# A change to a kernel

A Trainium2 kernel in raw Bass. Each change is traced through the code before it is run; then its result is given, and at the end why.

## The inputs

From the reference program:

~~~python
kernel_name = 'mk_xattn_ffn_d4_seqx_r8_16f22b'
~~~

The reference program's inputs, by name, type and shape:

~~~text
x: float32 [32, 128, 128]
ctx_1024: float32 [32, 128, 128]
mask_BxS2_ff1: float32 [32, 128]
mask_1x1xSxS2_bk0: bool [1, 1, 128, 128]
L0_xattn_Wq: float32 [128, 128]
L0_xattn_bq: float32 [128]
L0_xattn_Wk: float32 [128, 128]
L0_xattn_bk: float32 [128]
L0_xattn_Wv: float32 [128, 128]
L0_xattn_bv: float32 [128]
L0_xattn_Wo: float32 [128, 128]
L0_xattn_bo: float32 [128]
L0_ffn_gate_W: float32 [8, 128]
L0_ffn_expert_W: float32 [8, 128, 128]
L0_ffn_out_W: float32 [128, 128]
L1_xattn_wq: float32 [128, 128]
L1_xattn_wk: float32 [128, 128]
L1_xattn_wv: float32 [128, 128]
L1_xattn_ln_gamma: float32 [128]
L1_xattn_ln_beta: float32 [128]
L1_xattn_dense_w: float32 [128, 128]
L1_xattn_dense_b: float32 [128]
L1_ffn_Wg: float32 [8, 128]
L1_ffn_W1: float32 [8, 128, 512]
L1_ffn_b1: float32 [8, 512]
L1_ffn_W2: float32 [8, 512, 128]
L1_ffn_b2: float32 [8, 128]
L2_xattn_W_q: float32 [128, 128]
L2_xattn_b_q: float32 [128]
L2_xattn_W_k: float32 [128, 128]
L2_xattn_b_k: float32 [128]
L2_xattn_W_v: float32 [128, 128]
L2_xattn_b_v: float32 [128]
L2_xattn_W_o: float32 [128, 128]
L2_xattn_b_o: float32 [128]
L2_ffn_centroid: float32 [8, 128]
L2_ffn_Wg: float32 [8, 128, 342]
L2_ffn_bg: float32 [8, 342]
L2_ffn_W1: float32 [8, 128, 342]
L2_ffn_b1: float32 [8, 342]
L2_ffn_W2: float32 [8, 342, 128]
L2_ffn_b2: float32 [8, 128]
L3_xattn_Wq: float32 [1024, 128]
L3_xattn_bq: float32 [1024]
L3_xattn_Wk: float32 [1024, 128]
L3_xattn_bk: float32 [1024]
L3_xattn_Wv: float32 [1024, 128]
L3_xattn_bv: float32 [1024]
L3_xattn_Wo: float32 [128, 1024]
L3_xattn_bo: float32 [128]
L3_ffn_gate_w: float32 [8, 128]
L3_ffn_We: float32 [8, 128, 128]
~~~

## The kernel

This version passes the check below. Parts that the changes do not touch are left out, as marked.

~~~python
from contextlib import ExitStack
import concourse.bass as bass
from concourse import mybir
F32 = mybir.dt.float32
BF16 = mybir.dt.bfloat16
U8 = mybir.dt.uint8
I32 = mybir.dt.int32
ALU = mybir.AluOpType
ACT = mybir.ActivationFunctionType
AX = mybir.AxisListType
P = 128
B = 32
G = 4
NG = B // G
W = G * P
H = 16
DH = P // H
E = 8
# ... lines 19 to 27 left out
    def take(self, shape, dtype=F32):
        n = 1
        for s in shape:
            n *= s
        words = n if dtype == F32 else (n + 1) // 2
        words = (words + 15) // 16 * 16
        piece = self.tensor[:, self.at:self.at + words]
        self.at += words
        assert self.at <= self.words, self.at
        return self.shaped(piece, shape, n, dtype)
# ... lines 38 to 50 left out
def program(nc, t, out):
    ctx = ExitStack()
    with ctx:
# ... lines 54 to 58 left out
        mean = sb("mean", [P, B])
        var_eps = sb("var_eps", [P, B])
        rstd = sb("rstd", [P, B])
        ident = sb("ident", [P, P])
# ... lines 63 to 72 left out
        gates = {l: sb(f"gate{l}", [P, E]) for l in range(4)}
# ... lines 74 to 82 left out
        arena = Arena(sb("arena", [P, ARENA]), ARENA)
        pair = ctx.enter_context(nc.psum_tensor("pair", [P, 1024], F32))
        quad = ctx.enter_context(nc.psum_tensor("quad", [P, 2048], F32))
        single = [ctx.enter_context(nc.psum_tensor(f"single{i}", [P, 512], F32))[:] for i in range(2)]
        bank = [pair[:, 0:512], pair[:, 512:1024]] + [quad[:, 512 * i:512 * i + 512] for i in range(4)] + single
# ... lines 88 to 92 left out
        fw_in = {l: sem(f"fw_in{l}") for l in range(4)}
# ... lines 94 to 114 left out
        def mask_banks(pe, banks, masks):
            for r in range(2):
                rows = slice(64 * r, 64 * r + 64)
# ... lines 118 to 127 left out
        def load_sync(sp):
# ... lines 129 to 151 left out
            sp.dma_start(outw0[:], t["outw0"]).then_inc(fw_in[0], 16)
            sp.dma_start(gates[1][:], t["gate1"]).then_inc(fw_in[1], 16)
            sp.dma_start(wide[:, 0:4096], t["w1_1"]).then_inc(fw_in[1], 16)
            sp.dma_start(wide[:, 4096:8192], t["w2_1"]).then_inc(fw_in[1], 16)
            sp.dma_start(gates[2][:], t["gate2"]).then_inc(fw_in[0], 16)
            sp.dma_start(gates[3][:], t["gate3"]).then_inc(fw_in[3], 16)
            sp.dma_start(we3, t["we3"]).then_inc(fw_in[3], 16)
# ... lines 159 to 209 left out
        def rstd_of(pool, first):
            return pool.tensor_tensor(rstd[:, ds(first, G)], var_eps[:, ds(first, G)], neg_half[:], ALU.pow)
# ... lines 212 to 218 left out
        def first_rstd(pool, g):
            pool.wait_ge(setup_v, g + 1)
            rstd_of(pool, g * G).then_inc(setup_r, 1)
# ... lines 222 to 238 left out
        UNIT = 2 * G
        by_tile = nc.dram_tensor("tokens_by_expert", [E * REGION + E * P, ROW], F32).ap()
        done = nc.dram_tensor("outputs_by_choice", [2 * B * P, P], F32).ap()
# ... lines 242 to 249 left out
        d2, z2, key, sel1, sel2, sel, pos = (arena.hold([UNIT, E]) for _ in range(7))
# ... lines 251 to 336 left out
        def small_heads(l, phase):
# ... lines 338 to 350 left out
            ctxT = [arena.take([W]) for _ in range(2)]
            xn = [arena.take([G, P]) for _ in range(2)]
            xb = [arena.take([G, P]) for _ in range(2)]
            attnT = [arena.take([G, P]) for _ in range(2)]
            xnT = arena.take([W])
# ... lines 356 to 375 left out
            def load_ctx(sp, g):
                if g >= 2:
                    sp.wait_ge(s["v_mm"], g - 1)
                sp.dma_start(ctxT[g % 2], t["ctxT"][:, g * W:(g + 1) * W]).then_inc(s[f"ctx_in{g % 2}"], 16)
# ... lines 380 to 397 left out
            def tensor(pe):
                def turn_rows(g):
                    pe.wait_ge(s["xr_ready"], g + 1)
                    pe.wait_ge(s["k_evac"], min(g + 4, NG))
                    pe.wait_ge(s["x_done"], g + 1)
                    for j in range(G):
                        mm = pe.transpose(M[:, j * P:(j + 1) * P], xr[:, g * G + j, 0:P], ident[:])
                    mm.then_inc(s["rt_ready"], 1)
                def logits(g):
                    pe.wait_ge(s["rt_copied"], g + 1)
                    for j in range(G):
                        mm = pe.matmul(lg_part[:, j * E:(j + 1) * E], xrT[:, j * P:(j + 1) * P], gates[2][:],
                                       start=True, stop=True)
                    return mm
# ... lines 412 to 414 left out
                def turn(g):
                    pe.wait_ge(s["xn_ready"], g + 1)
                    if g >= 2:
                        pe.wait_ge(s["x_done"], g - 2)
                    elif g == 1:
                        pe.wait_ge(s["xnT_ready"], 1)
                    for j in range(G):
                        mm = pe.transpose(M[:, j * P:(j + 1) * P], xn[g % 2][:, j, :], ident[:])
                    mm.then_inc(s["tr_ready"], 1)
                def project_k(g, to):
                    pe.wait_ge(s[f"ctx_in{g % 2}"], 16 * (g // 2 + 1))
                    if g >= 2:
                        pe.wait_ge(s["xnT_ready"], g + 1)
                    pe.matmul(to, wk[:], ctxT[g % 2], start=True, stop=True).then_inc(s["k_ready"], 1)
                def project_q(g, to):
                    pe.wait_ge(s["xnT_ready"], g + 1)
# ... lines 431 to 434 left out
                    pe.matmul(to, wq[:], xnT, start=True, stop=True).then_inc(s["q_ready"], 1)
# ... lines 436 to 453 left out
                def scores(m, p):
# ... lines 455 to 458 left out
                    for r in range(2):
                        rows = strip(2 * p + r)
# ... lines 461 to 566 left out
            def scalar(act):
# ... lines 568 to 573 left out
                def evac_turn(g):
                    act.wait_ge(s["tr_ready"], g + 1)
                    if g >= 1:
                        act.wait_ge(s["q_ready"], g)
                    act.activation(xnT, M[:], ACT.Copy).then_inc(s["xnT_ready"], 1)
# ... lines 579 to 582 left out
                def evac_v(g, src):
# ... lines 584 to 586 left out
                    act.activation(diagonal(values[g % 2]),
                                   src.rearrange("p (c a e) -> p c a e", a=4, e=DH), ACT.Copy).then_inc(s["v_evac"], 1)
                def evac_rows(g):
                    act.wait_ge(s["rt_ready"], g + 1)
                    act.activation(xrT, M[:], ACT.Copy).then_inc(s["rt_copied"], 1)
                def turned_max(m):
                    act.wait_ge(s["mt_ready"], m + 1)
                    act.activation(mts[m % 2], O[:, 256:320].bitcast(BF16), ACT.Copy).then_inc(s["mts_ready"], 1)
# ... lines 595 to 597 left out
                act.activation(vcol, ident[:], ACT.Identity, bias=acol[l][:, 3:4], scale=0.0).then_inc(s["vcol_ready"], 1)
                if l == 2:
                    act.activation(cT2, gates[2][:], ACT.Square).then_inc(s["c_squared"], 1)
# ... lines 601 to 628 left out
            def vector(dve):
                def normed(g):
                    if l == 0:
                        dve.wait_ge(setup_r, g + 1)
                    if g >= 2:
                        dve.wait_ge(s["tr_ready"], g - 1)
                    for j in range(G):
                        n = g * G + j
                        mm = dve.tensor_scalar(xn[g % 2][:, j, :], x[:, n, :], mean[:, n:n + 1], rstd[:, n:n + 1],
                                               ALU.subtract, ALU.mult)
                    mm.then_inc(s["xn_ready"], 1)
# ... lines 640 to 643 left out
                def split_max(m):
# ... lines 645 to 649 left out
                    dve.scalar_tensor_tensor(out=lanes[:, :, 4:8], in0=wide_mx, scalar=-1.0, in1=lanes[:, :, 0:4],
                                             op0=ALU.mult, op1=ALU.subtract).then_inc(s["mhl_ready"], 1)
# ... lines 652 to 663 left out
                def route(k, slot):
# ... lines 665 to 671 left out
                    else:
                        find_rows(dve, k).then_inc(s["rows_ready"], 1)
                def rows_normal(g):
                    dve.wait_ge(s["rstd_ready"], g + 1)
# ... lines 676 to 752 left out
            def gpsimd(pool):
# ... lines 754 to 805 left out
                else:
                    for n in range(N):
# ... lines 808 to 816 left out
                        if j == 3 and g >= 1:
                            pool.wait_ge(s["stats_ready"], g)
                            rstd_of(pool, (g - 1) * G).then_inc(s["rstd_ready"], 1)
                        if n >= 16:
                            pool.wait_ge(s["rows_ready"], (n - 16) // UNIT + 1)
# ... lines 822 to 831 left out
        def rank_below(dve, logits, cmp, cmp2, rank, below, n=G):
# ... lines 833 to 847 left out
        def narrow(l, phase):
# ... lines 849 to 856 left out
            xn = [arena.take([G, P]) for _ in range(2)]
            xnT = arena.take([NG, W])
            logits, z, z2, ez, key, sel, sel2 = (arena.take([B, E]) for _ in range(7))
# ... lines 860 to 869 left out
            lg_bank = bank[7][:, 0:B * E]
# ... lines 871 to 881 left out
            def tensor(pe):
                def turn(g):
                    pe.wait_ge(s["xn_ready"], g + 1)
                    for j in range(G):
                        mm = pe.transpose(bank[g % 2][:, j * P:(j + 1) * P], xn[g % 2][:, j, :], ident[:])
                    mm.then_inc(s["tr_ready"], 1)
                def logits_of(g):
                    pe.wait_ge(s["xnT_ready"], g + 1)
# ... lines 890 to 893 left out
                    mm.then_inc(s["logits_ready"], 1)
                pe.wait_ge(fw_in[l], 16 * fw_loads[l])
# ... lines 896 to 924 left out
            def scalar(act):
                if l == 0:
                    act.wait_ge(s["fold_ready"], 1)
                    act.activation(folded.rearrange("p e m -> p (e m)"), bank[4][:, 0:2 * P], ACT.Copy).then_inc(s["folded"], 1)
                for g in range(NG):
                    act.wait_ge(s["tr_ready"], g + 1)
                    act.activation(xnT[:, g, :], bank[g % 2], ACT.Copy).then_inc(s["xnT_ready"], 1)
                act.wait_ge(s["logits_copied"], 1)
                act.activation(ez, z, ACT.Exp).then_inc(s["exp_ready"], 1)
# ... lines 934 to 947 left out
            def vector(dve):
                def normed(g):
                    if g >= 2:
                        dve.wait_ge(s["tr_ready"], g - 1)
                    for j in range(G):
                        n = g * G + j
                        mm = dve.tensor_scalar(xn[g % 2][:, j, :], x[:, n, :], mean[:, n:n + 1], rstd[:, n:n + 1],
                                               ALU.subtract, ALU.mult)
                    mm.then_inc(s["xn_ready"], 1)
# ... lines 957 to 986 left out
                dve.wait_ge(s["logits_ready"], NG)
# ... lines 988 to 995 left out
                dve.wait_ge(s["exp_ready"], 1)
# ... lines 997 to 1044 left out
            def gpsimd(pool):
                if l == 0:
                    for g in range(NG):
                        pool.wait_ge(s["stats_ready"], g + 1)
                        rstd_of(pool, g * G)
# ... lines 1050 to 1058 left out
                barrier(pool, phase)
            return sync, tensor, scalar, vector, gpsimd
        def linear_attention(phase):
            RING = 5
            s = twin_sems("pipelines", (
# ... lines 1064 to 1069 stand in the diff
            EPS_K = EPS_1 = 1e-6
            LOADS = 4 + 3 + 2 + 1
            arena.restart()
            ctxT = [arena.take([W]) for _ in range(2)]
            xn, xnT = arena.take([G, P]), arena.take([W])
            proj = [[arena.take([G, P]) for _ in range(3)] for _ in range(2)]
            v_wide = [arena.take([G, KW]) for _ in range(2)]
            qT = [arena.take([W]) for _ in range(2)]
            kvx = [arena.take([G, KW]) for _ in range(2)]
            att = [arena.take([G, P]) for _ in range(2)]
            attT = arena.take([W])
# ... lines 1081 to 1087 left out
            bnx, aggx = arena.take([G, 6]), arena.take([G, 2])
            gb, gcol = arena.take([3, P]), arena.take([2])
            em, em2 = arena.take([B]), arena.take([B])
            block_mask = arena.take([KW])
            w = arena.take([4, P])
# ... lines 1093 to 1100 stand in the diff
                here = 0 <= i < NG
# ... lines 1102 to 1115 stand in the diff
                    pe.wait_ge(ring_free[b], n)
                return ring[b]
            def ring_read(eng, key):
                b, _, serial = place[key]
                eng.wait_ge(s["ring_ready"], serial)
                return ring[b]
            def ring_copied(eng, key):
                b, n, _ = place[key]
                eng.wait_ge(ring_free[b], n + 1)
            def emptied(key):
                return ring_free[place[key][0]]
# ... lines 1127 to 1130 left out
            def sync(sp):
# ... lines 1132 to 1139 left out
                for g in range(NG):
                    if g >= 2:
                        sp.wait_ge(s["proj_ready"], 3 * (g - 1))
                    sp.dma_start(ctxT[g % 2], t["ctxT"][:, g * W:(g + 1) * W]).then_inc(s[f"ctx_in{g % 2}"], 16)
                barrier(sp, phase)
            def tensor(pe):
                def turn(g):
                    pe.wait_ge(s["xn_ready"], g + 1)
                    dst = ring_take(pe, ("turn", g))
                    for j in range(G):
                        mm = pe.transpose(dst[:, j * P:(j + 1) * P], xn[:, j, :], ident[:])
                    mm.then_inc(s["ring_ready"], 1)
                def project(g):
                    pe.wait_ge(s[f"ctx_in{g % 2}"], 16 * (g // 2 + 1))
                    for i, (n, dst, src) in enumerate(((1, K, ctxT[g % 2]), (2, V, ctxT[g % 2]), (0, Q, xnT))):
                        if n == 0:
                            ring_copied(pe, ("turn", g))
                        if g >= 1:
                            pe.wait_ge(s["proj_free"], 3 * (g - 1) + i + 1)
                        for j in range(G):
                            mm = pe.matmul(dst[:, j * P:(j + 1) * P], src[:, j * P:(j + 1) * P], w[:, n, :],
                                           start=True, stop=True)
                        mm.then_inc(s["proj_ready"], 1)
                def turn_q(g):
                    pe.wait_ge(s["proj_free"], 3 * g + 3)
                    dst = ring_take(pe, ("q", g))
                    for j in range(G):
                        mm = pe.transpose(dst[:, j * P:(j + 1) * P], proj[g % 2][0][:, j, :], ident[:])
                    mm.then_inc(s["ring_ready"], 1)
                def keys_values(g):
                    pe.wait_ge(s["k_final"], g + 1)
                    pe.wait_ge(s["v_ready"], g + 1)
                    for c in range(2):
                        dst = ring_take(pe, ("kv", g, c))
                        for a in range(2):
                            mm = pe.matmul(dst[:, a * KW:(a + 1) * KW], proj[g % 2][1][:, 2 * c + a, :],
                                           v_wide[g % 2][:, 2 * c + a, :], start=True, stop=True)
                        mm.then_inc(s["ring_ready"], 1)
                def attend(g):
                    pe.wait_ge(s["qT_ready"], g + 1)
                    pe.wait_ge(s["kv_masked"], g + 1)
                    for c in range(2):
                        dst = ring_take(pe, ("att", g, c))
                        for a in range(2):
                            j = 2 * c + a
                            mm = pe.matmul(dst[:, a * KW:(a + 1) * KW], qT[g % 2][:, j * P:(j + 1) * P],
                                           kvx[g % 2][:, j, :], start=True, stop=True)
                        mm.then_inc(s["ring_ready"], 1)
                def lift(g, j):
                    if j == 0:
                        pe.wait_ge(s["att_normed"], g + 1)
                    for c in range(2):
                        dst = ring_take(pe, ("swap", g, j, c))
                        for e in range(4):
                            mm = pe.transpose(dst[0:H, e * P:(e + 1) * P],
                                              att[g % 2][:, j, :].rearrange("p (h e) -> p h e", h=H)[:, :, 4 * c + e],
                                              ident[:])
                        mm.then_inc(s["ring_ready"], 1)
                def regroup(g):
                    dst = ring_take(pe, ("attT", g))
                    for j in range(G):
                        for c in range(2):
                            ring_copied(pe, ("swap", g, j, c))
                        pe.nop(nofuse=True)
                        for k in range(DH):
                            mm = pe.transpose(dst[:, j * P + k * H:j * P + (k + 1) * H], swap[0:H, j, k, :],
                                              ident[0:H, 0:H])
                    mm.then_inc(s["ring_ready"], 1)
                def output(g):
                    dst = ring_take(pe, ("y", g))
                    pe.matmul(dst, ones[0:1, :], gb[0:1, 2, :].unsqueeze(1).broadcast_to([1, G, P]),
                              start=True, stop=False, skip_group_check=True)
                    ring_copied(pe, ("attT", g))
                    for j in range(G):
# ... lines 1214 to 1221 stand in the diff
                        lift(i - 1, 0)
                    if 0 <= i + 1 < NG:
                        if i + 1 == 0:
                            pe.wait_ge(ww_in, 16 * LOADS)
# ... lines 1226 to 1231 stand in the diff
                    if 0 <= i < NG:
# ... lines 1233 to 1238 stand in the diff
                        regroup(i - 1)
                barrier(pe, phase)
            def scalar(act):
                def keep_turn(g):
                    src = ring_read(act, ("turn", g))
                    if g >= 1:
                        act.wait_ge(s["proj_ready"], 3 * (g - 1) + 3)
                    act.activation(xnT, src, ACT.Copy).then_inc(emptied(("turn", g)), 1)
                def normed(g):
                    act.wait_ge(s["rs_ready"], g + 1)
                    for i, src in ((1, K), (2, V), (0, Q)):
                        for j in range(G):
                            c = i * G + j
                            mm = act.activation(proj[g % 2][i][:, j, :], src[:, j * P:(j + 1) * P], ACT.Identity,
                                                bias=nm[g % 2][:, c:c + 1], scale=rs[g % 2][:, c:c + 1])
                        mm.then_inc(s["proj_free"], 1)
                def keep_q(g):
                    src = ring_read(act, ("q", g))
                    act.activation(qT[g % 2], src, ACT.Relu, bias=gcol[:, 1:2], scale=gcol[:, 0:1]
                                   ).then_inc(emptied(("q", g)), 1)
                def keep_swap(g, j, c):
                    src = ring_read(act, ("swap", g, j, c))
                    act.activation(swapped(j, c), src[0:H, :].rearrange("p (e n) -> p e n", e=4), ACT.Copy
                                   ).then_inc(emptied(("swap", g, j, c)), 1)
                def keep_attT(g):
                    src = ring_read(act, ("attT", g))
# ... lines 1265 to 1270 stand in the diff
                    for j in range(G):
                        mm = act.activation(y[g % 2][:, j, :], src[:, j * P:(j + 1) * P], ACT.Identity,
# ... lines 1273 to 1279 stand in the diff
                        for j, c in ((0, 0), (0, 1), (1, 0)):
# ... lines 1281 to 1286 stand in the diff
                    if 0 <= i + 1 < NG:
                        normed(i + 1)
                    if 0 <= i - 1 < NG:
# ... lines 1290 to 1295 stand in the diff
                    if g >= 1:
                        ring_read(dve, ("turn", g - 1))
                    for j in range(G):
                        n = g * G + j
                        mm = dve.tensor_scalar(xn[:, j, :], x[:, n, :], mean[:, n:n + 1], rstd[:, n:n + 1],
                                               ALU.subtract, ALU.mult)
                    mm.then_inc(s["xn_ready"], 1)
                def moments(g):
                    for serial, (i, src) in enumerate(((1, K), (2, V), (0, Q))):
                        dve.wait_ge(s["proj_ready"], 3 * g + serial + 1)
# ... lines 1306 to 1316 left out
                def finish_q(g):
                    ring_copied(dve, ("q", g))
                    dve.tensor_scalar(qT[g % 2], qT[g % 2], EPS_K, None, ALU.add).then_inc(s["qT_ready"], 1)
                def keep_swap(g, j, c):
                    src = ring_read(dve, ("swap", g, j, c))
                    dve.tensor_copy(swapped(j, c), src[0:H, :].rearrange("p (e n) -> p e n", e=4)
                                    ).then_inc(emptied(("swap", g, j, c)), 1)
                def mask_kv(g):
                    for c in range(2):
                        src = ring_read(dve, ("kv", g, c))
                        dve.tensor_tensor(kvx[g % 2][:, 2 * c:2 * c + 2, :],
                                          src[:, 0:2 * KW].rearrange("p (a k) -> p a k", a=2),
                                          block_mask.unsqueeze(1).broadcast_to([P, 2, KW]), ALU.mult
                                          ).then_inc(emptied(("kv", g, c)), 1)
                    dve.drain().then_inc(s["kv_masked"], 1)
                def normalise(g):
                    views = []
                    for c in range(2):
                        src = ring_read(dve, ("att", g, c))
# ... lines 1336 to 1340 left out
                    for c in range(2):
# ... lines 1342 to 1346 left out
                        mm.then_inc(emptied(("att", g, c)), 1)
                    dve.drain().then_inc(s["att_normed"], 1)
                def moments_y(g):
                    src = ring_read(dve, ("y", g))
# ... lines 1351 to 1356 left out
                    dve.tensor_scalar(vey[g % 2], aggy[g % 2][:, :, 1], EPS_1, None, ALU.add
                                      ).then_inc(s["yvar_ready"], 1)
                def residual(g):
                    dve.wait_ge(s["yg_ready"], g + 1)
                    dve.wait_ge(s["xb_ready"], g + 1)
# ... lines 1362 to 1367 stand in the diff
                        finish_k(i)
                    if 0 <= i + 1 < NG:
                        moments(i + 1)
                    if 1 <= i + 3 < NG:
# ... lines 1372 to 1388 stand in the diff
                    pool.wait_ge(s["var_ready"], g + 1)
                    pool.tensor_tensor(rs[g % 2], ve[g % 2], half, ALU.pow)
                    pool.drain()
                    pool.tensor_tensor(nm[g % 2], agg[g % 2][:, :, 0], rs[g % 2], ALU.mult)
                    pool.drain()
                    pool.tensor_scalar(nm[g % 2], nm[g % 2], -1.0, None, ALU.mult).then_inc(s["rs_ready"], 1)
                def affine_k(g):
                    k = proj[g % 2][1]
                    pool.wait_ge(s["proj_free"], 3 * g + 1)
# ... lines 1398 to 1400 left out
                def affine_v(g):
                    v = proj[g % 2][2]
                    em_g, em2_g = (e[:, g * G:(g + 1) * G] for e in (em, em2))
                    pool.wait_ge(s["proj_free"], 3 * g + 2)
# ... lines 1405 to 1420 left out
                def affine_y(g):
                    ring_copied(pool, ("y", g))
# ... lines 1423 to 1442 left out
                for i in range(-2, NG + 3):
# ... lines 1444 to 1446 left out
                    if 0 <= i - 2 < NG:
                        scales_y(i - 2)
                    if 0 <= i + 1 < NG:
                        affine_v(i + 1)
                    if 0 <= i - 2 < NG:
# ... lines 1452 to 1465 stand in the diff
            K, F = 64, 512
# ... lines 1467 to 1473 stand in the diff
            work = arena.take([2, P])
            best = arena.take([2, E])
            sel, selT = arena.take([2, P]), arena.take([2, P])
            slot = arena.take([B, E])
            iota = arena.take([K])
# ... lines 1479 to 1488 left out
            lg_bank = bank[2][:, 0:B * E]
            w1 = wide[:, 0:E * F].rearrange("p (e f) -> p e f", e=E)
            w2 = wide[:, E * F:2 * E * F].rearrange("p (e b m) -> p e b m", e=E, b=FB)
            def sync(sp):
                sp.dma_start(b1c, t["b1_1"]).then_inc(fw_in[1], 16)
                for e in range(E):
                    row = t["b2_1"][e].rearrange("(a n) -> a n", a=1)
# ... lines 1496 to 1506 stand in the diff
                        if not first:
                            pe.wait_ge(s["x_done"], g)
                    if not (first and j == 0):
                        pe.wait_ge(s["ga_evac"], G * g + j)
                    pe.matmul(bank[0][:], xn[u][:, j, :], onehot[j % 2].rearrange("p e k -> p (e k)"),
                              start=True, stop=True).then_inc(s["ga_ready"], 1)
                    pe.wait_ge(s["pg_ready"], G * g + j + 1)
                    if not (first and j == 0):
                        pe.wait_ge(s["pt_evac"], G * g + j)
                    for k in range(E // 2):
                        mm = pe.transpose(bank[1][:, k * P:(k + 1) * P],
# ... lines 1518 to 1533 stand in the diff
                                      gate_of[:, 16 * k:16 * k + 16, :].rearrange("p b e -> p (b e)"), ident[:])
                mm.then_inc(s["gT_ready"], 1)
                pe.wait_ge(s["sel_ready"], 1)
                for k in range(2):
                    mm = pe.transpose(bank[5][:, k * P:(k + 1) * P], sel[:, k, :], ident[:])
                mm.then_inc(s["selT_ready"], 1)
                pe.wait_ge(s["selT_copied"], 1)
                pe.matmul(bank[6][:, 0:2 * P], upper, selT.rearrange("p a k -> p (a k)"),
# ... lines 1542 to 1544 left out
                def first(g, u, e):
                    for f in range(FB):
                        pe.wait_ge(s["h_evac"], (E * g + e) * FB + f + 1)
                        pe.matmul(bank[2 + f][:, 0:G * K], w1[:, e, f * P:(f + 1) * P], exT[u][:, e, :],
                                  start=True, stop=True).then_inc(s["h_ready"], 1)
                def second(g, pair, batches):
# ... lines 1551 to 1553 left out
                    for j in batches:
                        for f in range(FB):
                            for r in range(2):
                                e = 2 * pair + r
                                mm = pe.matmul(bank[6 + pair % 2][K * r:K * r + K, j * P:(j + 1) * P],
# ... lines 1559 to 1562 left out
                def group(g, u, last):
# ... lines 1564 to 1582 left out
                    for j in range(G):
                        for k in range(E // 2):
                            mm = pe.matmul(bank[0][:, j * P:(j + 1) * P], weightedT[u][:, j, k, :], out2[:, k, j, :],
                                           start=(k == 0), stop=(k == E // 2 - 1), skip_group_check=True)
                    mm.then_inc(s["y_ready"], 1)
# ... lines 1588 to 1596 stand in the diff
                def prep(g, u, j):
                    act.wait_ge(s["ga_ready"], G * g + j + 1)
                    act.activation(exT[u][:, :, j * K:(j + 1) * K], bank[0][:].rearrange("p (e k) -> p e k", e=E),
                                   ACT.Copy).then_inc(s["ga_evac"], 1)
                    act.wait_ge(s["pt_ready"], G * g + j + 1)
                    act.activation(weightedT[u][:, j, :, :].rearrange("p e k -> p (e k)"), bank[1][:],
                                   ACT.Copy).then_inc(s["pt_evac"], 1)
# ... lines 1604 to 1606 left out
                def group(g, u, last):
                    for e in range(E):
                        for f in range(FB):
                            n = (E * g + e) * FB + f
                            act.wait_ge(s["h_ready"], n + 1)
                            act.activation(h1T[e % 4][:, f, :], bank[2 + f][:, 0:G * K], ACT.Gelu_apprx_tanh,
# ... lines 1613 to 1618 left out
                loop(act, group)
                barrier(act, phase)
            def vector(dve):
                def normed(g, u, done):
                    for j in range(G):
# ... lines 1624 to 1634 stand in the diff
                    return col.unsqueeze(2).broadcast_to([P, B, E])
                dve.tensor_reduce(top, lg, AX.X, ALU.max)
                dve.drain()
                dve.tensor_tensor(lg, lg, bc(top), ALU.subtract).then_inc(s["shifted_ready"], 1)
                dve.wait_ge(s["exp_ready"], 1)
# ... lines 1640 to 1643 left out
                dve.tensor_tensor(gate_of, gate_of, bc(total), ALU.mult).then_inc(s["gates_ready"], 1)
                dve.wait_ge(s["gT_ready"], 1)
                dve.tensor_copy(work.rearrange("p a k -> p (a k)"), bank[4][:, 0:2 * P])
# ... lines 1647 to 1656 left out
                dve.tensor_copy(selT.rearrange("p a k -> p (a k)"), bank[5][:, 0:2 * P]).then_inc(s["selT_copied"], 1)
                dve.wait_ge(s["pos_ready"], 1)
                flat = slot.rearrange("p b e -> p (b e)")
                dve.tensor_tensor(flat, bank[6][:, 0:2 * P], selT.rearrange("p a k -> p (a k)"), ALU.mult)
# ... lines 1661 to 1672 left out
                normed(0, 0, s["xg_ready"])
# ... lines 1674 to 1697 left out
            def gpsimd(pool):
# ... lines 1699 to 1704 left out
                pool.drain().then_inc(fw_in[1], 16)
# ... lines 1706 to 1724 left out
        def gated_experts(phase):
# ... lines 1726 to 1759 left out
            lg_bank, count_bank = bank[2], bank[3][:, 0:2 * UNIT * E]
            cols_bank = bank[4][0:FR, 0:2 * FB * TILES]
            turn_bank, g_bank, u_bank, y_bank = bank[0:2], bank[2:4], bank[4:6], bank[6:8]
            def sync(sp):
                sp.dma_start(brow[0:E, :], t["bias_2"]).then_inc(fw_in[2], 16)
# ... lines 1765 to 1773 left out
                sp.wait_ge(s["shifted_ready"], 1)
            def tensor(pe):
                for g in range(2):
# ... lines 1777 to 1779 left out
                    mm.then_inc(s["tr_ready"], 1)
# ... lines 1781 to 1786 left out
                mm.then_inc(s["logits_ready"], 1)
                pe.wait_ge(s["sel_ready"], 1)
                count_chosen(pe, count_bank).then_inc(s["counts_ready"], 1)
                pe.wait_ge(fw_in[2], 16 * fw_loads[2])
# ... lines 1791 to 1795 left out
                def turn_tile(n):
# ... lines 1797 to 1799 left out
                    pe.transpose(turn_bank[n % 2][:, 0:P], tokens[:, n, 0:P], ident[:]).then_inc(s["turned"], 1)
# ... lines 1801 to 1815 left out
                def second(n, e):
                    if n >= 2:
                        pe.wait_ge(s["y_copied"], n - 1)
                    dst = y_bank[n % 2][:, 0:P]
# ... lines 1820 to 1834 left out
            def scalar(act):
                for g in range(2):
                    act.wait_ge(s["tr_ready"], g + 1)
                    act.activation(xrT[g], bank[g], ACT.Copy).then_inc(s["xrT_ready"], 1)
                act.wait_ge(fw_in[2], 16 * fw_loads[2])
# ... lines 1840 to 1843 left out
                def copy_weights(n):
# ... lines 1845 to 1847 left out
                    act.activation(wt[n % 2], wide[:, ds(e * STEP, 2 * F)], ACT.Copy).then_inc(s["w_ready"], 1)
# ... lines 1849 to 1860 left out
                act.wait_ge(s["shifted_ready"], 1)
                act.activation(gap, gap, ACT.Exp).then_inc(s["exp_ready"], 1)
            def vector(dve):
                for g in range(2):
                    normal_rows(dve, 2 * K + g).then_inc(s["xr_ready"], 1)
                dve.wait_ge(fw_in[2], 16 * fw_loads[2])
# ... lines 1867 to 1869 left out
                dve.wait_ge(s["logits_ready"], 1)
# ... lines 1871 to 1878 left out
                find_rows(dve, K).then_inc(s["rows_ready"], 1)
# ... lines 1880 to 1959 left out
                dve.drain().then_inc(s["shifted_ready"], 1)
                dve.wait_ge(s["exp_ready"], 1)
# ... lines 1962 to 1967 left out
            def gpsimd(pool):
# ... lines 1969 to 1975 left out
                pool.drain().then_inc(fw_in[2], 16)
                for n in range((K - 1) * UNIT, K * UNIT):
                    scatter(pool, n)
                pool.wait_ge(s["rows_ready"], 1)
# ... lines 1980 to 1993 left out
        def load_wide2(sp):
            F = 342
            by_expert = wide[:, 0:E * (2 * F + 3 * P)].rearrange("p (e f) -> p e f", e=E)
            sp.dma_start(by_expert[:, :, 0:2 * F], t["wgu_2"]).then_inc(fw_in[2], 16)
            sp.dma_start(by_expert[0:F // 3 + 1, :, 2 * F:], t["w2_2"]).then_inc(fw_in[2], 16)
        def wide_heads(phase):
            RING = 4
# ... lines 2001 to 2006 left out
            ring_ready = [s[f"ring_ready{b}"] for b in range(RING)]
# ... lines 2008 to 2018 left out
            ctxT = [arena.take([W]) for _ in range(2)]
            xb = [arena.take([G, P]) for _ in range(2)]
            attnT = [arena.take([HB, P]) for _ in range(2)]
            xn, xnT = arena.take([G, P]), arena.take([W])
# ... lines 2023 to 2061 left out
            def ring_take(pe, key):
                b, n = place[key]
                if n:
                    pe.wait_ge(ring_free[b], n)
                return ring[b]
            def ring_read(eng, key):
                b, n = place[key]
                eng.wait_ge(ring_ready[b], n + 1)
                return ring[b]
            def filled(key):
                return ring_ready[place[key][0]]
            def emptied(key):
                return ring_free[place[key][0]]
            def ring_copied(eng, key):
                b, n = place[key]
                eng.wait_ge(ring_free[b], n + 1)
            def load_results(sp, g):
                if g >= 2:
                    sp.wait_ge(gated["stats_ready"], g - 1)
                for i in range(2):
                    rows = slice((i * B + g * G) * P, (i * B + g * G + G) * P)
# ... lines 2083 to 2094 left out
            def rstd_results(pool, g):
                pool.wait_ge(gated["stats_ready"], g + 1)
                rstd_of(pool, g * G).then_inc(gated["rstd_ready"], 1)
            def sync(sp):
# ... lines 2099 to 2104 left out
                for g in range(NG):
# ... lines 2106 to 2108 left out
                    sp.dma_start(ctxT[g % 2], t["ctxT"][:, g * W:(g + 1) * W]).then_inc(s[f"ctx_in{g % 2}"], 16)
                barrier(sp, phase)
            def tensor(pe):
                def turn(g):
                    pe.wait_ge(s["xn_ready"], g + 1)
                    dst = ring_take(pe, ("turn", g))
                    for j in range(G):
                        mm = pe.transpose(dst[:, j * P:(j + 1) * P], xn[:, j, :], ident[:])
                    mm.then_inc(filled(("turn", g)), 1)
                def project(n, g, c):
                    dst = ring_take(pe, (n, g, c))
# ... lines 2120 to 2132 left out
                def scores(t):
# ... lines 2134 to 2140 left out
                    for i in range(4):
                        for r in range(2):
                            rows = slice(64 * r, 64 * r + 64)
# ... lines 2144 to 2148 left out
                def turn_probs(t):
                    for r in range(2):
                        dst = ring_take(pe, ("pt", t, r))
# ... lines 2152 to 2155 left out
                def attend(t):
# ... lines 2157 to 2161 left out
                    dst = ring_take(pe, ("o", t))
# ... lines 2163 to 2169 left out
                def output(n):
                    ring_copied(pe, ("o", 2 * n + 1))
                    dst = ring_take(pe, ("y", n))
# ... lines 2173 to 2179 left out
                dst = ring_take(pe, ("cvec", 0))
# ... lines 2181 to 2209 left out
            def scalar(act):
                def turned(g):
                    src = ring_read(act, ("turn", g))
                    act.activation(xnT, src, ACT.Copy).then_inc(emptied(("turn", g)), 1)
                def keep(n, g, c):
                    src = ring_read(act, (n, g, c))
                    if n == "q":
                        act.activation(qT[g % 2][:, c, :], src, ACT.Identity, bias=bcol[:, 3, c:c + 1],
                                       scale=SCALE).then_inc(emptied((n, g, c)), 1)
                    elif n == "v":
                        j, a = divmod(c, 2)
                        act.activation(values[g % 2][:, j, a * 512:(a + 1) * 512], src, ACT.Copy
                                       ).then_inc(emptied((n, g, c)), 1)
# ... lines 2223 to 2230 left out
                def copy_o(t):
                    src = ring_read(act, ("o", t))
                    act.activation(attnT[t // 2 % 2][:, 4 * (t % 2):4 * (t % 2) + 4, :].rearrange("p a q -> p (a q)"),
                                   src, ACT.Copy).then_inc(emptied(("o", t)), 1)
# ... lines 2235 to 2261 left out
            def vector(dve):
                def normed(g):
                    dve.wait_ge(gated["rstd_ready"], g + 1)
                    for j in range(G):
                        n = g * G + j
                        mm = dve.tensor_scalar(xn[:, j, :], x[:, n, :], mean[:, n:n + 1], rstd[:, n:n + 1],
                                               ALU.subtract, ALU.mult)
                    mm.then_inc(s["xn_ready"], 1)
                def keep(n, g, c):
                    src = ring_read(dve, (n, g, c))
                    if n == "k":
                        dve.tensor_scalar(kT[g % 2][:, c, :], src, bcol[:, 1, c:c + 1], None, ALU.add
                                          ).then_inc(emptied((n, g, c)), 1)
                    elif n == "v":
                        j, a = divmod(c, 2)
                        dve.tensor_copy(values[g % 2][:, j, a * 512:(a + 1) * 512], src
                                        ).then_inc(emptied((n, g, c)), 1)
# ... lines 2279 to 2285 left out
                def copy_pt(t, r):
                    src = ring_read(dve, ("pt", t, r))
                    dve.tensor_copy(probsT[t % 2][:, 4 * r:4 * r + 4, :].rearrange("p a q -> p (a q)"), src
                                    ).then_inc(emptied(("pt", t, r)), 1)
                def residual(n):
# ... lines 2291 to 2294 left out
                    mm.then_inc(emptied(("y", n)), 1)
# ... lines 2296 to 2315 left out
                dve.tensor_tensor(cvec, src[:, 0:P], bo, ALU.add).then_inc(emptied(("cvec", 0)), 1)
# ... lines 2317 to 2469 left out
~~~

## The check

Each version is built for the chip and then run in the instruction-level simulator with its race detector on. The run must end, and the outputs must be finite and agree with the reference within bounds. A version can fail by a data race, a semaphore race, a deadlock, NaN or inf, wrong values, a read of memory that it has not written, or a refusal by the build. The simulator fills memory that was never written with NaN and refuses most reads of bytes that still belong to an earlier tile.

## Change 1, to the kernel above

~~~diff
--- before.py
+++ after.py
@@ -1064,6 +1064,7 @@
                 "ctx_in0", "ctx_in1", "xn_ready", "proj_ready", "proj_free", "var_ready", "rs_ready", "kg_ready",
                 "k_final", "v_ready", "qT_ready", "kv_masked", "att_normed", "yvar_ready", "yrs_ready", "yn_ready",
                 "yg_ready", "xb_ready", "x_done", "stats_ready", "ring_ready", "masks_ready",
+                "rstd_ready", "rows_ready", "logits_ready",
                 "ring_free0", "ring_free1", "ring_free2", "ring_free3", "ring_free4"))
             ring_free = [s[f"ring_free{b}"] for b in range(RING)]
             KW = P + H
@@ -1093,8 +1094,11 @@
             half = arena.take([3 * G])
             ones = arena.take([P])
             swap = arena.take([G, DH, P])
+            rows = [arena.take([G, P]) for _ in range(2)]
             Q, K, V = bank[0:3]
+            lg_bank = V[:, 0:B * E]
             ring = bank[3:8]
+            gated_at = {NG - 1: (0, 1), NG: (2, 3), NG + 1: (4, 5), NG + 2: (6, 7)}
             def stages(i):
                 def swaps(j):
                     return (("swap", i - 1, j, 0), ("swap", i - 1, j, 1)) if 0 <= i - 1 < NG else ()
@@ -1102,14 +1106,16 @@
                 yield from (("q", i),) if here else ()
                 yield from swaps(0)
                 yield from (("turn", i + 2),) if 0 <= i + 2 < NG else ()
+                yield from (("rows", g) for g in gated_at.get(i, ()) if g < 5)
                 for j in (1, 2, 3):
                     yield from swaps(j)
                 yield from (("kv", i, 0), ("kv", i, 1)) if here else ()
                 yield from (("y", i - 2),) if 0 <= i - 2 < NG else ()
+                yield from (("rows", g) for g in gated_at.get(i, ()) if g >= 5)
                 yield from (("att", i, 0), ("att", i, 1)) if here else ()
                 yield from (("attT", i - 1),) if 0 <= i - 1 < NG else ()
             place = {key: (n % RING, n // RING, n + 1)
-                     for n, key in enumerate(key for i in range(-2, NG + 2) for key in stages(i))}
+                     for n, key in enumerate(key for i in range(-2, NG + 3) for key in stages(i))}
             def ring_take(pe, key):
                 b, n, _ = place[key]
                 if n:
@@ -1214,8 +1220,24 @@
                         mm = pe.matmul(dst[:, j * P:(j + 1) * P], attT[:, j * P:(j + 1) * P], w[:, 3, :],
                                        start=False, stop=True, skip_group_check=True)
                     mm.then_inc(s["ring_ready"], 1)
+                def turn_rows(g):
+                    pe.wait_ge(s["rows_ready"], g + 1)
+                    dst = ring_take(pe, ("rows", g))
+                    for j in range(G):
+                        mm = pe.transpose(dst[:, j * P:(j + 1) * P], rows[g % 2][:, j, :], ident[:])
+                    mm.then_inc(s["ring_ready"], 1)
+                def logits(g):
+                    if g == 0:
+                        pe.wait_ge(fw_in[1], 16 * 3)
+                        pe.wait_ge(s["proj_free"], 3 * NG)
+                    ring_copied(pe, ("rows", g))
+                    for j in range(G):
+                        n = g * G + j
+                        mm = pe.matmul(lg_bank[:, n * E:(n + 1) * E], ctxT[g % 2][:, j * P:(j + 1) * P], gates[1][:],
+                                       start=True, stop=True)
+                    mm.then_inc(s["logits_ready"], 1)
                 pe.wait_ge(s["masks_ready"], 1)
-                for i in range(-2, NG + 2):
+                for i in range(-2, NG + 3):
                     if 0 <= i < NG:
                         turn_q(i)
                     if 0 <= i - 1 < NG:
@@ -1226,6 +1248,9 @@
                         project(i + 1)
                     if 0 <= i + 2 < NG:
                         turn(i + 2)
+                    for g in gated_at.get(i, ()):
+                        if g < 5:
+                            turn_rows(g)
                     if 0 <= i - 1 < NG:
                         for j in (1, 2, 3):
                             lift(i - 1, j)
@@ -1233,6 +1258,11 @@
                         keys_values(i)
                     if 0 <= i - 2 < NG:
                         output(i - 2)
+                    for g in gated_at.get(i, ()):
+                        if g >= 5:
+                            turn_rows(g)
+                    for g in gated_at.get(i, ()):
+                        logits(g)
                     if 0 <= i < NG:
                         attend(i)
                     if 0 <= i - 1 < NG:
@@ -1265,6 +1295,13 @@
                     act.activation(attT.rearrange("p (j h k) -> p j k h", j=G, h=H),
                                    src.rearrange("p (j k h) -> p j k h", j=G, h=H), ACT.Copy
                                    ).then_inc(emptied(("attT", g)), 1)
+                def keep_rows(g):
+                    src = ring_read(act, ("rows", g))
+                    if g >= 2:
+                        act.wait_ge(s["logits_ready"], g - 1)
+                    else:
+                        act.wait_ge(s["proj_ready"], 3 * NG)
+                    act.activation(ctxT[g % 2], src, ACT.Copy).then_inc(emptied(("rows", g)), 1)
                 def normed_y(g):
                     act.wait_ge(s["yrs_ready"], g + 1)
                     src = ring_read(act, ("y", g))
@@ -1273,7 +1310,7 @@
                                             bias=nmy[g % 2][:, j:j + 1], scale=rsy[g % 2][:, j:j + 1])
                     mm.then_inc(emptied(("y", g)), 1)
                 act.wait_ge(ww_in, 16 * LOADS)
-                for i in range(-2, NG + 2):
+                for i in range(-2, NG + 3):
                     if 0 <= i < NG:
                         keep_q(i)
                     if 0 <= i - 1 < NG:
@@ -1281,6 +1318,9 @@
                             keep_swap(i - 1, j, c)
                     if 0 <= i + 2 < NG:
                         keep_turn(i + 2)
+                    for g in gated_at.get(i, ()):
+                        if g < 5:
+                            keep_rows(g)
                     if 0 <= i - 1 < NG:
                         for j, c in ((1, 1), (2, 0), (3, 0)):
                             keep_swap(i - 1, j, c)
@@ -1290,6 +1330,9 @@
                         keep_attT(i - 1)
                     if 0 <= i - 2 < NG:
                         normed_y(i - 2)
+                    for g in gated_at.get(i, ()):
+                        if g >= 5:
+                            keep_rows(g)
                 barrier(act, phase)
             def vector(dve):
                 def normed(g):
@@ -1362,6 +1405,16 @@
                     dve.tensor_tensor(x[:, g * G:(g + 1) * G, :], xb[g % 2], y[g % 2], ALU.add).then_inc(s["x_done"], 1)
                     dve.drain()
                     stats_of(dve, g * G, bnx, aggx).then_inc(s["stats_ready"], 1)
+                def normed_rows(g):
+                    dve.wait_ge(s["rstd_ready"], g + 1)
+                    if g >= 2:
+                        ring_read(dve, ("rows", g - 2))
+                    for j in range(G):
+                        n = g * G + j
+                        mm = dve.tensor_scalar(rows[g % 2][:, j, :], x[:, n, :], mean[:, n:n + 1], rstd[:, n:n + 1],
+                                               ALU.subtract, ALU.mult)
+                    mm.then_inc(s["rows_ready"], 1)
+                rows_at = {NG - 1: (0, 1), NG: (2, 3)}
                 normed(0)
                 for i in range(-2, NG + 3):
                     if 0 <= i < NG:
@@ -1372,17 +1425,25 @@
                         normed(i + 3)
                     if 0 <= i < NG:
                         finish_q(i)
+                    for g in rows_at.get(i, ()):
+                        normed_rows(g)
                     if 0 <= i - 1 < NG:
                         keep_swap(i - 1, 2, 1)
                         keep_swap(i - 1, 3, 1)
                     if 0 <= i < NG:
                         mask_kv(i)
+                    if i == NG:
+                        normed_rows(4)
                     if 0 <= i - 2 < NG:
                         moments_y(i - 2)
+                    if i == NG + 1:
+                        normed_rows(5)
                     if 0 <= i - 3 < NG:
                         residual(i - 3)
                     if 0 <= i < NG:
                         normalise(i)
+                normed_rows(6)
+                normed_rows(7)
                 barrier(dve, phase)
             def gpsimd(pool):
                 def scales(g):
@@ -1452,14 +1513,14 @@
                         affine_y(i - 2)
                     if 0 <= i - 3 < NG:
                         pool.wait_ge(s["stats_ready"], i - 2)
-                        rstd_of(pool, (i - 3) * G)
+                        rstd_of(pool, (i - 3) * G).then_inc(s["rstd_ready"], 1)
                     if 0 <= i - 1 < NG:
                         shifted(i - 1)
                 barrier(pool, phase)
             return sync, tensor, scalar, vector, gpsimd
         def expert_choice(phase):
             s = twin_sems("experts", (
-                "xn_ready", "tr_ready", "xnT_ready", "logits_ready", "shifted_ready", "exp_ready", "gates_ready",
+                "shifted_ready", "exp_ready", "gates_ready",
                 "gT_ready", "sel_ready", "selT_ready", "selT_copied", "pos_ready",
                 "xg_ready", "oh_ready", "pg_ready", "ga_ready", "ga_evac", "pt_ready", "pt_evac", "h_ready",
                 "h_evac", "w2_ready", "o2_evac", "y_ready", "x_done", "stats_ready"))
@@ -1467,7 +1528,6 @@
             FB = F // P
             arena.restart()
             xn = [arena.take([G, P]) for _ in range(2)]
-            xnT = [arena.take([W]) for _ in range(2)]
             lg = arena.take([B, E])
             gate_of = arena.take([B, E])
             top, total = arena.take([B]), arena.take([B])
@@ -1496,11 +1556,6 @@
                     sp.dma_start(b2p[K * (e % 2):K * (e % 2) + K, e // 2, :], row.broadcast_to([K, P])).then_inc(fw_in[1], 16)
                 barrier(sp, phase)
             def tensor(pe):
-                def turn(g):
-                    pe.wait_ge(s["xn_ready"], g + 1)
-                    for j in range(G):
-                        mm = pe.transpose(bank[g % 2][:, j * P:(j + 1) * P], xn[g % 2][:, j, :], ident[:])
-                    mm.then_inc(s["tr_ready"], 1)
                 def prep(g, u, j, first=False):
                     pe.wait_ge(s["oh_ready"], G * g + j + 1)
                     if j == 0:
@@ -1518,16 +1573,6 @@
                                           weighted[j % 2][:, 2 * k:2 * k + 2, :].rearrange("p e k -> p (e k)"), ident[:])
                     mm.then_inc(s["pt_ready"], 1)
                 pe.wait_ge(fw_in[1], 16 * fw_loads[1])
-                turn(0)
-                for g in range(NG):
-                    if g + 1 < NG:
-                        turn(g + 1)
-                    pe.wait_ge(s["xnT_ready"], g + 1)
-                    for j in range(G):
-                        n = g * G + j
-                        mm = pe.matmul(lg_bank[:, n * E:(n + 1) * E], xnT[g % 2][:, j * P:(j + 1) * P], gates[1][:],
-                                       start=True, stop=True)
-                    mm.then_inc(s["logits_ready"], 1)
                 pe.wait_ge(s["gates_ready"], 1)
                 for k in range(2):
                     mm = pe.transpose(bank[4][:, k * P:(k + 1) * P],
@@ -1588,9 +1633,6 @@
                 loop(pe, group)
                 barrier(pe, phase)
             def scalar(act):
-                for g in range(NG):
-                    act.wait_ge(s["tr_ready"], g + 1)
-                    act.activation(xnT[g % 2], bank[g % 2], ACT.Copy).then_inc(s["xnT_ready"], 1)
                 act.wait_ge(s["shifted_ready"], 1)
                 act.activation(gate_of.rearrange("p b e -> p (b e)"), lg.rearrange("p b e -> p (b e)"),
                                ACT.Exp).then_inc(s["exp_ready"], 1)
@@ -1624,11 +1666,6 @@
                         mm = dve.tensor_scalar(xn[u][:, j, :], x[:, ds(g * G + j, 1), :], mean[:, ds(g * G + j, 1)],
                                                rstd[:, ds(g * G + j, 1)], ALU.subtract, ALU.mult)
                     mm.then_inc(done, 1)
-                for g in range(NG):
-                    if g >= 2:
-                        dve.wait_ge(s["tr_ready"], g - 1)
-                    normed(g, g % 2, s["xn_ready"])
-                dve.wait_ge(s["logits_ready"], NG)
                 dve.tensor_copy(lg.rearrange("p b e -> p (b e)"), lg_bank)
                 dve.drain()
                 def bc(col):
~~~

### Trace

1. Hunks in order.
 - Semaphores: "pipelines" gains `rstd_ready`, `rows_ready`, `logits_ready`.
 - Buffers: `rows` (2 x [G, P], 1024 words per partition); `lg_bank = V[:, 0:B * E]` (bank 2, columns 0-255); `gated_at` = {7:(0,1), 8:(2,3), 9:(4,5), 10:(6,7)}.
 - `stages` and `place`: new "rows" ring keys, range to i = 10.
 - tensor: `turn_rows`, `logits` (into bank 2, from `ctxT` and `gates[1]`), one more trip.
 - scalar: `keep_rows` copies a ring bank into `ctxT[g % 2]`, one more trip.
 - vector: `normed_rows` writes `rows`; calls at i = 7, 8, 9 and after the loop.
 - gpsimd: `rstd_of` gains an increment.
 - `expert_choice`: four semaphores, `xnT`, and its turn/logits code on PE, ACT and DVE go; `dve.tensor_copy(..., lg_bank)` now opens the DVE stream after `normed` is defined.

2. Does the `place` order equal the PE issue order? For each i, `stages` gives q, swaps 0, turn, rows below 5, swaps 1-3, kv, y, rows from 5, att, attT. PE issues `turn_q`, `lift(i-1,0)`, `project`, `turn`, `turn_rows` g<5, `lift` 1-3, `keys_values`, `output`, `turn_rows` g>=5, `logits`, `attend`, `regroup`. `project` and `logits` take no slot. The orders agree, so the serials match `ring_ready`. At i = 10 only rows 6 and 7 are yielded.

3. Trip i = 7 on the ring. After kv6_0, kv6_1, y4, att6_0, att6_1, attT5 come q7, sw00, sw01, rows0, rows1, sw10, sw11, sw20, sw21, sw30. Rows0 reuses att6_1's bank, freed by `normalise(6)`; rows1 reuses attT5's, freed by `keep_attT(5)`. sw21 needs rows0 freed: ACT does 00, 01, 10, then `keep_rows(0)`, `keep_rows(1)`, then 11, 20, 30. sw10 needs only q7 freed, so ACT can reach `keep_rows`. DVE reaches `normed_rows(0)` after `finish_q(7)` and before its swaps; it needs `rstd_ready` 1 and 2, given by Pool at i = 3 and 4. No cycle in this trip.

4. Trip i = 8. Ring: y5, att7_0, att7_1, attT6, sw00, sw01 (y5's bank), rows2 (att7_0), rows3 (att7_1), sw10 (attT6), sw11, sw20, sw21 (rows2), sw30 (rows3), sw31, y6, attT7. `keep_rows(2)` waits `logits_ready` >= 1, from `logits(0)` in trip 7. DVE `normed_rows(2)` needs `rstd_ready` 3 and the rows0 transposes, both earlier. `normed_rows(4)` needs `rstd_ready` 5: `residual(4)` is DVE trip 7, and Pool trip 7 must first pass `affine_y(5)`, which waits for ACT's `normed_y(5)` in ACT trip 7. That depends on `moments_y(5)` in DVE trip 7, before the wait. Satisfied.

5. Trips 9 and 10. Ring: rows4 (sw21's bank), y7 (sw30's), rows5 (sw31's), rows6 (y6's), rows7 (attT7's). DVE at 9 does `moments_y(7)` before `normed_rows(5)`. PE issues rows4 and y7 before rows5, and `normed_rows(4)` was done at DVE trip 8, so y7 comes. `normed_rows(5)` needs `rstd_ready` 6: `residual(5)` is DVE trip 8, and Pool trip 8 follows `affine_y(6)`, which needs `normed_y(6)` in ACT trip 8 after `keep_attT(7)`. That needs PE `regroup(7)`, after `logits(2)` and `logits(3)`; these need `keep_rows(3)`, which waits `logits_ready` 2. All earlier. `normed_rows(6)` and `normed_rows(7)` come after `residual(7)`; Pool's range reaches i = 10, so `rstd_ready` reaches 8. `keep_rows(7)` waits 6, which `logits(5)` gave no earlier than as the sixth increment. No deadlock found.

6. Is `ctxT` still in use when ACT overwrites it? For g<2, `act.wait_ge(s["proj_ready"], 3 * NG)` waits for 24, the last projection; those matmuls waited on the ctx DMAs, so both the DMA writes and the PE reads are ordered first. For g>=2, `logits_ready` g-1 covers `logits(g-2)`. On the reading side, `ring_copied(pe, ("rows", g))` stands ahead of each `logits(g)`.

7. Is `rows[g % 2]` overwritten early? `ring_read(dve, ("rows", g - 2))` waits for those transposes, and the Trainium skill's TensorE page says matmuls complete in program order, so the shared `ring_ready` count is sound.

8. Bank 2: could `logits(0)` write over V while it is read? `pe.wait_ge(s["proj_free"], 3 * NG)` needs ACT's `normed(7)` for K, V, Q. ACT waited `rs_ready`, hence Pool's `scales`, hence `var_ready` from DVE `moments(7)`. Both readers precede. Each logits matmul is `start=True, stop=True` on its own eight columns. The Trainium skill's PSUM page says a first matmul clears bits and not data, so the earlier columns keep their values. No later `project` exists (the last is at i = 6).

9. `gates[1]`: `fw_in[1]` >= 48. Visible increments before this point are the gate, `w1_1` and `w2_1` loads, 16 each, so 48 means all three. The other visible ones (`b1c`, the `b2` rows, Pool's drain) belong to `expert_choice`, after the barrier that must already keep its arena writes off this phase. Further loads in the omitted lines cannot be seen.

10. DVE operands: `x` group g is finished in `residual(g)` and drained; `mean` comes from `stats_of`, whose increment Pool waits on before `rstd_ready`. The DRAIN-is-no-fence warning is thus met by a semaphore round trip through Pool. The `rstd` read waits for Pool's own increment.

11. Removed waits in `expert_choice`: DVE's `logits_ready` NG, PE's `xnT_ready` and `xn_ready`, ACT's and DVE's `tr_ready`. Nothing printed names them or `xnT` any more. Could DVE read bank 2 before `logits(6)` and `logits(7)` land? Only the barrier stands there, and its body is omitted. Before the change, Pool's final `rstd_of(pool, (i - 3) * G)` had no increment and the next phase's DVE read `rstd` after the barrier, so on Pool at least it likely covers completion. The same helper is called for PE. `lg_bank` names the same bank and columns in both phases.

12. Values: the `normed_rows` formula equals that of the removed `normed` calls, with the same groups and gate. Operands are fp32; ACT reads PSUM and writes SBUF; Pool touches no PSUM. Space: 1024 words are added to this phase's arena, whose limit `ARENA` is omitted, so the total cannot be formed. The semaphore total is not printed either.

13. Weighing: no printed line gives a race, cycle or wrong value. The riskiest access is DVE's unguarded read of `lg_bank` after the phase, closed by `barrier(pe, phase)` with its unseen body; the reuse of V is closed by `pe.wait_ge(s["proj_free"], 3 * NG)`. What remains is the unseen arena limit. The forecast is that it should pass.

Verdict before the run: it passes the check (chance of passing: 83 in 100).

### Result

The version passed the check. It also gave the right result on a Trainium2 chip.

## Why change 1 passed

A near version deadlocked:

~~~text
DeadlockException: Deadlock detected!
simulate(): machine quiescent with 11 timeline(s) still parked — deadlock:
  Core 0: DVE waits for ACT, ACT waits for PE, PE waits for DVE.
  The program has branches, so an instruction said to be still to come may never run.
  Core 0: DVE is stuck at I-23030 (TensorCopy, kernel.py:1365): pipelines_20 (Sem188) is 105 and must be >= 111. ACT I-20404 (Activation, kernel.py:2252) would add 1, but comes 1134 instructions after I-17880, where ACT is stuck; 136 more instructions would add to it.
[cut]
~~~

From that version to this one:

~~~diff
--- before.py
+++ after.py
@@ -1415,5 +1415,5 @@
                                                ALU.subtract, ALU.mult)
                     mm.then_inc(s["rows_ready"], 1)
-                rows_at = {NG - 1: (0, 1), NG: (2, 3, 4)}
+                rows_at = {NG - 1: (0, 1), NG: (2, 3)}
                 normed(0)
                 for i in range(-2, NG + 3):
@@ -1426,4 +1426,6 @@
                     if 0 <= i < NG:
                         finish_q(i)
+                    for g in rows_at.get(i, ()):
+                        normed_rows(g)
                     if 0 <= i - 1 < NG:
                         keep_swap(i - 1, 2, 1)
@@ -1431,6 +1433,6 @@
                     if 0 <= i < NG:
                         mask_kv(i)
-                    for g in rows_at.get(i, ()):
-                        normed_rows(g)
+                    if i == NG:
+                        normed_rows(4)
                     if 0 <= i - 2 < NG:
                         moments_y(i - 2)
~~~

The place most open to breakage is DVE trip i = 7. PE issues `turn_rows(0)` and `turn_rows(1)` before `lift` for j = 1 to 3, so DVE must give `rows_ready` before it asks for a swap that PE issues later. The `for g in rows_at.get(i, ())` loop, placed after `finish_q(i)` and ahead of `keep_swap(i - 1, 2, 1)`, does that.

The near version ran this loop only after the swaps and `mask_kv(i)`. Counting `stages` from 1, trip 6 ends at serial 102; then q is 103, the first two swaps 104 and 105, rows 106 and 107, and ("swap", 6, 2, 1) is 111. `ring_ready` stands at position 20 of the semaphore list, counting from 0. So "pipelines_20 (Sem188) is 105 and must be >= 111" is DVE inside `keep_swap(6, 2, 1)`, while PE likely stands at `pe.wait_ge(s["rows_ready"], g + 1)` for g = 0, and ACT waits for PE. DVE's increment stood behind its own wait.

The message says "DVE waits for ACT" because an ACT instruction would add to Sem188. In the printed code of this phase only PE increments `ring_ready`, so that is likely a later reuse.

The deciding rule comes from the code: each engine here meets its waits in program order.

The trace in hindsight. Step 3 decided it: it noted that DVE runs `normed_rows(0)` "before its swaps", which is exactly what the near version lacked, and it found no cycle in trip 7. Steps 4 and 5 carried the same check through trips 8 to 10, and their bank reuses recount correctly.

Steps 8, 11 and 12 rested partly on left-out lines: where `var_ready` is incremented, the body of `barrier`, and `ARENA` with the semaphore total. The result settles that the build accepts the space and the semaphores, and that the race detector found nothing in the read of `lg_bank` after the phase. The chip run separately gave the right result. Step 13 ranked that read as riskiest, although the order in trip 7 was where a near version broke.

To carry over. When new work is added to engines that share one ring with serial counts, place each producer ahead of every wait on its own engine for a serial that the consumer issues after the new slot. Count the serials of the first trip that carries the new work.
